# Phase 1 software pipeline: later square and row-maximum stages on ScalarE and VectorE, with the LayerNorm statistics steps reordered

A Trainium2 kernel in raw Bass, reviewed for correctness before it was run.

## The reference

~~~python
import numpy as np
import jax
import jax.numpy as jnp
def _softmax(x, axis=-1):
    return jax.nn.softmax(x, axis=axis)
def _gelu(x):
    return jax.nn.gelu(x, approximate=True)
def _silu(x):
    return jax.nn.silu(x)
def _sigmoid(x):
    return jax.nn.sigmoid(x)
def _layernorm(x, axis=-1, eps=1e-05):
    m = jnp.mean(x, axis=axis, keepdims=True)
    v = jnp.var(x, axis=axis, keepdims=True)
    return (x - m) / jnp.sqrt(v + eps)
def _scatter_add(tgt, idx, src, axis=0):
    return tgt.at[idx].add(src)
def _segment_sum(src, seg, n):
    return jax.ops.segment_sum(src, seg, n)
kernel_name = 'mk_xattn_ffn_d1_seqx_r2_a58471'
def setup_inputs(seed: int=0):
    np.random.seed(seed)
    _w = jnp.asarray
    def _rec_inputs():
        import jax
        import jax.numpy as jnp
        _rk = jax.random.key(seed)
        x = -0.0003929 + 0.9999 * jax.random.normal(jax.random.fold_in(_rk, 1), (4, 2048, 512), jnp.float32)
        _lenS = 2048 - jax.random.randint(jax.random.fold_in(_rk, 7), (4,), 0, max(1, 2048 // 4) + 1, jnp.int32)
        _lenS2 = 77 - jax.random.randint(jax.random.fold_in(_rk, 8), (4,), 0, max(1, 77 // 4) + 1, jnp.int32)
        _ctx_2048P = jax.random.normal(jax.random.fold_in(_rk, 11), (4, 16, 1024), jnp.float32)
        _ctx_2048c = jax.random.dirichlet(jax.random.fold_in(_rk, 511), 0.3 * jnp.ones((16,), jnp.float32), (4, 77))
        _ctx_2048t = jnp.einsum('bsk,bkd->bsd', _ctx_2048c, _ctx_2048P)
        _ctx_2048t = _ctx_2048t * jax.lax.rsqrt(jnp.mean(jnp.square(_ctx_2048t)) + 1e-12) * 0.953939
        ctx_2048 = 4.13588e-05 + 0.999923 * (_ctx_2048t + 0.3 * jax.random.normal(jax.random.fold_in(_rk, 611), (4, 77, 1024), jnp.float32))
        _validS = jnp.arange(2048)[None, :] < _lenS[:, None]
        _validS2 = jnp.arange(77)[None, :] < _lenS2[:, None]
        _causal = jnp.tril(jnp.ones((2048, 2048), dtype=bool))
        mask_BxS2_if0 = jnp.where(jnp.ones((4, 77), dtype=bool), 4, 0).astype(jnp.int32)
        return (x, ctx_2048, mask_BxS2_if0)
    x, ctx_2048, mask_BxS2_if0 = _rec_inputs()
    def _L0_xattn_setup():
        import jax, jax.numpy as jnp
        import numpy as np
        B, L, P = (4, 2048, 512)
        D_MODEL = 512
        D_GLOBAL = 1024
        HEADDIM = 32
        EPSILON = 0.001
        RMS_EPS = 1e-05
        def rmsnorm(x, g, eps=RMS_EPS):
            var = jnp.mean(jnp.square(x), axis=-1, keepdims=True)
            return x * jax.lax.rsqrt(var + eps) * g
        def _hnet_depool(h, h_patch_full, patch_lens):
            h_patch = h_patch_full[..., :D_MODEL]
            bsz, plen = (h_patch.shape[0], h_patch.shape[1])
            seqlen = h.shape[1]
            logp = jnp.full((bsz, plen), -EPSILON, dtype=jnp.float32)
            bidx = jnp.cumsum(patch_lens, axis=1) - 1
            boundary_mask = jnp.zeros((bsz, seqlen), dtype=jnp.int32)
            boundary_mask = boundary_mask.at[jnp.arange(bsz)[:, None], bidx].set(1)
            dt = (-jnp.log(-jnp.expm1(logp))).astype(h_patch.dtype)
            x = h_patch / dt[..., None]
            n_heads = D_MODEL // HEADDIM
            A = -jnp.ones((n_heads,), dtype=jnp.float32)
            bcoef = jnp.exp(logp).astype(h_patch.dtype)
            x4 = x.reshape(bsz, plen, n_heads, HEADDIM)
            a = jnp.exp(dt[:, :, None] * A[None, None, :])
            u = (dt * bcoef)[:, :, None, None] * x4
            a_b = jnp.broadcast_to(a[..., None], u.shape)
            def comb(lft, rgt):
                aL, uL = lft
                aR, uR = rgt
                return (aL * aR, uL * aR + uR)
            _, s = jax.lax.associative_scan(comb, (a_b, u), axis=1)
            depool = s.reshape(bsz, plen, D_MODEL)
            plug = jnp.clip(jnp.cumsum(boundary_mask, axis=1) - 1, 0, plen - 1)
            depool_out = depool[jnp.arange(bsz)[:, None], plug]
            return depool_out + h
        key = jax.random.key(seed)
        k1, k2, k3, k4 = jax.random.split(key, 4)
        embeds = jax.random.normal(k1, (B, L, D_MODEL), dtype=jnp.float32)
        patch_embeds = jax.random.normal(k2, (B, P, D_GLOBAL), dtype=jnp.float32)
        patch_lens = jnp.full((B, P), L // P, dtype=jnp.int64)
        W_in = jax.random.normal(k3, (D_MODEL, D_MODEL), dtype=jnp.float32) * 0.02
        b_in = jnp.zeros((D_MODEL,), dtype=jnp.float32)
        g_res = jnp.ones((D_MODEL,), dtype=jnp.float32)
        g_init = jnp.ones((D_GLOBAL,), dtype=jnp.float32)
        return {'embeds': embeds, 'patch_embeds': patch_embeds, 'patch_lens': patch_lens, 'W_in': W_in, 'b_in': b_in, 'g_res': g_res, 'g_init': g_init}
    _L0_xattn_all = _L0_xattn_setup()
    _L0_xattn_in = {k: v for k, v in _L0_xattn_all.items() if k in ('W_in', 'b_in', 'g_res', 'g_init')}
    del _L0_xattn_all
    def _L0_ffn_setup():
        import jax, jax.numpy as jnp
        import numpy as np
        QMAX = 127.0
        def _ste_round(v):
            return v + jax.lax.stop_gradient(jnp.round(v) - v)
        def _act_fake_quant(x, clip_factor):
            scale = jax.nn.sigmoid(clip_factor) * jnp.max(jnp.abs(x)) / QMAX
            return jnp.clip(_ste_round(x / scale), -QMAX - 1.0, QMAX) * scale
        def _weight_fake_quant(w):
            scale = jnp.max(jnp.abs(w), axis=1, keepdims=True) / QMAX
            return jnp.clip(_ste_round(w / scale), -QMAX - 1.0, QMAX) * scale
        key = jax.random.key(seed)
        k1, k2, k3, k4 = jax.random.split(key, 4)
        B, S, H, I = (8, 4096, 512, 1408)
        return {'x': jax.random.normal(k1, (B, S, H), dtype=jnp.float32), 'clip_x': jnp.full((1,), 4.0, dtype=jnp.float32), 'clip_down': jnp.full((1,), 4.0, dtype=jnp.float32), 'w_gate': jax.random.normal(k2, (I, H), dtype=jnp.float32) * 0.02, 'w_up': jax.random.normal(k3, (I, H), dtype=jnp.float32) * 0.02, 'w_down': jax.random.normal(k4, (H, I), dtype=jnp.float32) * 0.02}
    _L0_ffn_all = _L0_ffn_setup()
    _L0_ffn_in = {k: v for k, v in _L0_ffn_all.items() if k in ('clip_x', 'clip_down', 'w_gate', 'w_up', 'w_down')}
    del _L0_ffn_all
    return {'x': x, 'ctx_2048': ctx_2048, 'mask_BxS2_if0': mask_BxS2_if0, 'L0_xattn_W_in': _L0_xattn_in['W_in'], 'L0_xattn_b_in': _L0_xattn_in['b_in'], 'L0_xattn_g_res': _L0_xattn_in['g_res'], 'L0_xattn_g_init': _L0_xattn_in['g_init'], 'L0_ffn_clip_x': _L0_ffn_in['clip_x'], 'L0_ffn_clip_down': _L0_ffn_in['clip_down'], 'L0_ffn_w_gate': _L0_ffn_in['w_gate'], 'L0_ffn_w_up': _L0_ffn_in['w_up'], 'L0_ffn_w_down': _L0_ffn_in['w_down']}
def reference(x, ctx_2048, mask_BxS2_if0, L0_xattn_W_in, L0_xattn_b_in, L0_xattn_g_res, L0_xattn_g_init, L0_ffn_clip_x, L0_ffn_clip_down, L0_ffn_w_gate, L0_ffn_w_up, L0_ffn_w_down):
    import jax
    import jax.numpy as jnp
    def _L0_xattn_ref(embeds, patch_embeds, patch_lens, W_in, b_in, g_res, g_init):
        import jax, jax.numpy as jnp
        import numpy as np
        B, L, P = (4, 2048, 512)
        D_MODEL = 512
        D_GLOBAL = 1024
        HEADDIM = 32
        EPSILON = 0.001
        RMS_EPS = 1e-05
        def rmsnorm(x, g, eps=RMS_EPS):
            var = jnp.mean(jnp.square(x), axis=-1, keepdims=True)
            return x * jax.lax.rsqrt(var + eps) * g
        def _hnet_depool(h, h_patch_full, patch_lens):
            h_patch = h_patch_full[..., :D_MODEL]
            bsz, plen = (h_patch.shape[0], h_patch.shape[1])
            seqlen = h.shape[1]
            logp = jnp.full((bsz, plen), -EPSILON, dtype=jnp.float32)
            bidx = jnp.cumsum(patch_lens, axis=1) - 1
            boundary_mask = jnp.zeros((bsz, seqlen), dtype=jnp.int32)
            boundary_mask = boundary_mask.at[jnp.arange(bsz)[:, None], bidx].set(1)
            dt = (-jnp.log(-jnp.expm1(logp))).astype(h_patch.dtype)
            x = h_patch / dt[..., None]
            n_heads = D_MODEL // HEADDIM
            A = -jnp.ones((n_heads,), dtype=jnp.float32)
            bcoef = jnp.exp(logp).astype(h_patch.dtype)
            x4 = x.reshape(bsz, plen, n_heads, HEADDIM)
            a = jnp.exp(dt[:, :, None] * A[None, None, :])
            u = (dt * bcoef)[:, :, None, None] * x4
            a_b = jnp.broadcast_to(a[..., None], u.shape)
            def comb(lft, rgt):
                aL, uL = lft
                aR, uR = rgt
                return (aL * aR, uL * aR + uR)
            _, s = jax.lax.associative_scan(comb, (a_b, u), axis=1)
            depool = s.reshape(bsz, plen, D_MODEL)
            plug = jnp.clip(jnp.cumsum(boundary_mask, axis=1) - 1, 0, plen - 1)
            depool_out = depool[jnp.arange(bsz)[:, None], plug]
            return depool_out + h
        h = rmsnorm(embeds, g_res)
        h = jnp.einsum('bld,ed->ble', h, W_in) + b_in
        h_patch = rmsnorm(patch_embeds, g_init)
        return _hnet_depool(h, h_patch, patch_lens)
    def _L0_ffn_ref(x, clip_x, clip_down, w_gate, w_up, w_down):
        import jax, jax.numpy as jnp
        import numpy as np
        QMAX = 127.0
        def _ste_round(v):
            return v + jax.lax.stop_gradient(jnp.round(v) - v)
        def _act_fake_quant(x, clip_factor):
            scale = jax.nn.sigmoid(clip_factor) * jnp.max(jnp.abs(x)) / QMAX
            return jnp.clip(_ste_round(x / scale), -QMAX - 1.0, QMAX) * scale
        def _weight_fake_quant(w):
            scale = jnp.max(jnp.abs(w), axis=1, keepdims=True) / QMAX
            return jnp.clip(_ste_round(w / scale), -QMAX - 1.0, QMAX) * scale
        xq = _act_fake_quant(x, clip_x[0])
        gate = jnp.einsum('bsh,ih->bsi', xq, _weight_fake_quant(w_gate))
        up = jnp.einsum('bsh,ih->bsi', xq, _weight_fake_quant(w_up))
        h = _act_fake_quant(jax.nn.silu(gate) * up, clip_down[0])
        return jnp.einsum('bsi,hi->bsh', h, _weight_fake_quant(w_down))
    x = x + _L0_xattn_ref(_layernorm(x, axis=-1), ctx_2048, mask_BxS2_if0, L0_xattn_W_in, L0_xattn_b_in, L0_xattn_g_res, L0_xattn_g_init)
    x = x + _L0_ffn_ref(_layernorm(x, axis=-1), L0_ffn_clip_x, L0_ffn_clip_down, L0_ffn_w_gate, L0_ffn_w_up, L0_ffn_w_down)
    return x
_drawn_inputs = setup_inputs
def setup_inputs(seed=0):
    import zlib
    import numpy as np
    out = dict(_drawn_inputs(seed))
    spreads = {'L0_xattn_b_in': (0.0, 0.1), 'L0_xattn_g_res': (1.0, 0.2), 'L0_xattn_g_init': (1.0, 0.2)}
    factors = {}
    for name, (base, spread) in spreads.items():
        noise = np.random.default_rng([zlib.crc32(name.encode()), seed]).standard_normal(out[name].shape)
        drawn = base * np.exp(spread * noise) if base else spread * noise
        out[name] = jnp.asarray(drawn.astype(out[name].dtype))
    for name, factor in factors.items():
        out[name] = (out[name] * factor).astype(out[name].dtype)
    return out
~~~

## The kernel before

This version passed the check below.

Parts that the change does not touch are left out, as marked.

~~~python
import math
from contextlib import ExitStack
import numpy as np
import concourse.bass as bass
from concourse import mybir
F32 = mybir.dt.float32
F16 = mybir.dt.float16
BF16 = mybir.dt.bfloat16
I32 = mybir.dt.int32
ALU = mybir.AluOpType
ACT = mybir.ActivationFunctionType
AX = mybir.AxisListType
P = 128
BATCH, SEQ, D = 4, 2048, 512
DG = 1024
NP = 77
INNER = 1408
TILES = BATCH * SEQ // P
GT = 4
GROUPS = TILES // GT
GTOK = GT * P
KC = D // P
IC = INNER // P
PAIRS = GROUPS // 2
PT = 2 * GT
PARTS = ((0, 4), (4, 8), (8, IC))
LN_EPS, RMS_EPS, EPSILON = 1e-5, 1e-5, 1e-3
QMAX = 127.0
MAGIC = 1.5 * 2.0 ** 23
X_UP = 2.0 ** 11
W_TOP = 256.0
HOT = 2.0 ** 15
TAB_TOP = X_UP * W_TOP / HOT
# ... lines 34 to 36 left out
def build(nc, x_in, ctx_in, lens_in, w_in, b_in, g_res, g_init, clip_x, clip_down, w_gate, w_up, w_down, out):
    x_v = x_in.rearrange("b s d -> (b s) d").rearrange("(g p j) d -> g p (j d)", g=GROUPS, p=P)
    out_v = out.rearrange("b s d -> (b s) d").rearrange("(g p j) d -> g p (j d)", g=GROUPS, p=P)
    h_dram = nc.dram_tensor("h_spill", [GROUPS, P, IC * GTOK], F32).ap()
    es = ExitStack()
    with es:
        def sb(name, shape, dt):
            return es.enter_context(nc.sbuf_tensor(name, shape, dt))
        def sem(name):
            return es.enter_context(nc.semaphore(name))
        xs = sb("xs", [P, TILES * D], F32)
        x2 = xs[:, :].rearrange("p (t d) -> p t d", d=D)
        wgu = sb("wgu", [P, 2 * KC * INNER], BF16)
# ... lines 50 to 59 left out
        wlo = view(4096, 4096, F16).rearrange("p (k e) -> p k e", k=KC)
        hot = view(8192, 16384, F16)[0:NP, :].rearrange("q (g p j) -> q g p j", g=GROUPS, j=GT)
        hot_b = view(8192, 16384, F16)[0:NP, :].rearrange("q (b t) -> q b t", b=BATCH)
        tabhi = view(24576, 4096, F16)[0:NP, :].rearrange("q (b e) -> q b e", b=BATCH)
# ... lines 64 to 99 left out
        def small(name, n, dt=F32):
            return sb(name, [P, n], dt)
        nm2 = small("nm2", TILES)
        ssq = small("ssq", TILES)
        msq = small("msq", TILES)
        r2 = small("r2", TILES)
        bq = small("bq", TILES)
        t64 = view(32768, 256, F32)
        wmax = scratch(122624, 4 * (2 * IC + KC), F32)
# ... lines 109 to 119 left out
        nm = small("nm", 2 * GT)
        sum2 = small("sum2", PT)
        sc = small("sc", 24)
        gcol = small("gcol", KC)
# ... lines 124 to 128 left out
        NAMES = ("wtop", "wtop_all", "inv_m", "w_up", "tab_up", "down", "clipx", "clipd", "sigx", "sigd",
# ... lines 130 to 133 left out
        bank = [es.enter_context(nc.psum_tensor(f"bank{i}", [P, 512], F32)) for i in range(8)]
# ... lines 135 to 145 left out
        x_loaded = [sem("x_loaded_even"), sem("x_loaded_odd")]
        (stats_done, aggr_done, var_ready, std_ready, rr_done, norm_ready, xn_done, turned, hi_done, lo_done,
         mm_done, x2_done, mean_done, sq_done, max_done) = [sem(n) for n in (
            "stats_done aggr_done var_ready std_ready rr_done norm_ready xn_done turned hi_done lo_done "
            "mm_done x2_done mean_done sq_done max_done").split()]
        (xvar_ready, xstd_done, xmax_ready, xroot_done, xscale_ready, v_done, rnd_done, xq_done, xq_turned,
# ... lines 152 to 160 left out
        class At:
# ... lines 162 to 164 left out
            def tile(self, off):
                return PT * self.i + off
            def group(self, off):
                return 2 * self.i + off
            def chunk(self, off):
                return 2 * IC * self.i + off
            def col(self, off):
                t = self.tile(off)
                return slice(t, t + 1) if self.static else bass.ds(t, 1)
            def batch(self, off):
                return self.tile(off) // (SEQ // P)
            def loads(self, n):
                return self.i + (n + 1) // 2
            def has(self, off, unit, total):
                return not self.static or 0 <= unit * self.i + off < total
        def pairs(eng, body):
            body(At(0))
            with eng.Fori(1, PAIRS - 1) as i:
                body(At(i))
            body(At(PAIRS - 1))
        @block.sync
        def _(sp):
# ... lines 187 to 203 left out
            def load_x(at):
                for h in range(2):
                    at_least(sp, x_loaded[h], 16 * at.i)
                    sp.dma_start(xs[:, bass.ds(at.group(h) * (GT * D), GT * D)],
                                 x_v[at.group(h), :, :]).then_inc(x_loaded[h], 16)
            load_x(At(0))
            with sp.Fori(1, PAIRS) as i:
                load_x(At(i))
            def store_h(at):
                for h in range(2):
                    if at.static and at.group(h) == GROUPS - 1:
                        continue
                    for p, (c0, c1) in enumerate(PARTS):
# ... lines 217 to 225 left out
            for p in range(3):
                sp.wait_ge(h_stored[p], 16 * (GROUPS - 1))
            sp.wait_ge(up_done, GROUPS * IC)
            for go in load_h(0, 1):
                go()
            def step(at):
                for h in range(2):
                    if at.has(h + 2, 2, GROUPS):
                        for p, go in enumerate(load_h(at.group(h + 1), h)):
                            sp.wait_ge(hr_done, 3 * at.group(h) + p + 1)
                            go()
                    if at.has(h - 1, 2, GROUPS):
                        store_out(at, h - 1)
            def store_out(at, off):
                sp.wait_ge(y_added, 4 * at.group(off) + 4)
                group = GROUPS - 1 if at.static and at.group(off) == 0 else at.group(off - 1)
                sp.dma_start(out_v[group, :, :], xs[:, bass.ds(group * (GT * D), GT * D)]).then_inc(
                    stored[off % 2], 16)
            pairs(sp, step)
            store_out(At(PAIRS), -1)
            for h in range(2):
                sp.wait_ge(stored[h], 16 * PAIRS)
        @block.gpsimd
        def _(pool):
# ... lines 250 to 280 left out
            def add_y(at):
                for m in range(PT):
                    t = TILES - GT + m if at.static and at.group(m // GT) == 0 else at.tile(m - GT)
                    pool.wait_ge(y_scaled, at.tile(m + 1))
# ... lines 285 to 287 left out
        def _(pe):
# ... lines 289 to 329 left out
            def turn(at, off):
                pe.wait_ge(xn_done, at.tile(off + 1))
                at_least(pe, lo_done, at.tile(off - 1))
# ... lines 333 to 336 left out
            def product(at, off):
                z = off % 2
                ps = psO[z][:, :]
                pe.wait_ge(hi_done, at.tile(off + 1))
                at_least(pe, x2_done, at.tile(off - 1))
# ... lines 342 to 348 left out
                pe.wait_ge(lo_done, at.tile(off + 1))
# ... lines 350 to 352 left out
            def phase1(at):
                for m in range(PT):
                    if at.has(m + 1, PT, TILES):
                        turn(at, m + 1)
                    product(at, m)
            turn(At(0), 0)
            pairs(pe, phase1)
            def turn_xq(at, goff, jj):
# ... lines 361 to 367 left out
            def phase2(at):
                for h in range(2):
                    pe.wait_ge(xqT_done, 2 * at.group(h) + 2)
                    for c in range(IC):
# ... lines 372 to 381 left out
                        last.then_inc(up_done, 1)
                        if c in (4, 7) and at.has(h + 1, 2, GROUPS):
                            turn_xq(at, h + 1, (4, 7).index(c))
            turn_xq(At(0), 0, 0)
            turn_xq(At(0), 0, 1)
            pairs(pe, phase2)
            for c in range(KC):
                k = 2 * IC + c
                last = nc.tensor.matmul(bank[4][:, c * P:(c + 1) * P], wscale[:, k:k + 1].to_broadcast([P, P]),
                                        id32[:, :], start=True, stop=True)
            last.then_inc(sdrow_done, 1)
            def phase3(at):
                for h in range(2):
                    if at.static and at.i == 0 and h == 1:
                        pe.wait_ge(sdrow_taken, 1)
                    at_least(pe, y_scaled, at.tile(GT * (h - 1)))
                    for p, (c0, c1) in enumerate(PARTS):
                        pe.wait_ge(hq_done, 3 * at.group(h) + p + 1)
                        for c in range(c0, c1):
                            for j in range(GT):
                                last = nc.tensor.matmul(bank[4 * h + j][:, :], hq[:, c, j * P:(j + 1) * P],
                                                        wdT[:, c, :], start=(c == 0), stop=(c == IC - 1))
                                if c == IC - 1:
                                    last.then_inc(y_summed, 1)
                        if p < 2:
                            last.then_inc(part_used, 1)
            pairs(pe, phase3)
        @block.scalar
        def _(act):
            act.wait_ge(ctx_loaded, 16)
            for b in range(BATCH):
                if b:
                    act.wait_ge(act_step, b)
                nc.scalar.activation(squares, ctx_s[:, b, :], ACT.Square,
                                     accum_out=css[0:NP, b:b + 1]).then_inc(act_step, 1)
            act.wait_ge(act_step, BATCH)
            act.wait_ge(par_in, 6 * 16)
            nc.scalar.activation(s("sigx", 2), s("clipx", 2), ACT.Exp, scale=-1.0).then_inc(clips_exp, 1)
            act.wait_ge(ctx_var, 1)
            nc.scalar.activation(css[0:NP, BATCH:2 * BATCH], css[0:NP, BATCH:2 * BATCH], ACT.Sqrt).then_inc(ctx_std, 1)
            def shift(w):
                act.wait_ge(inv_ready, w + 1)
                raw, tiles = ((raw_g, IC), (raw_u, IC), (raw_d, KC))[w]
                rows = raw.rearrange("p (c d) -> p c d", c=tiles)
                for c in range(tiles):
                    k = w * IC + c
                    last = nc.scalar.activation(rows[:, c, :], rows[:, c, :], ACT.Identity, scale=winv[:, k:k + 1],
                                                bias=magic[:, 0:1])
                last.then_inc(shifted, 1)
            shift(0)
            act.wait_ge(w_scaled, 1)
            nc.scalar.copy(whi.rearrange("p k e -> p (k e)"), wp).then_inc(whi_done, 1)
            act.wait_ge(tab_scaled, 1)
            nc.scalar.copy(tabhi.rearrange("q b e -> q (b e)"), dep).then_inc(tabhi_done, 1)
            shift(1)
            shift(2)
            n = 0
            for w in range(3):
                for c0 in range(0, IC, 2):
                    act.wait_ge(wt_turned, n + 1)
                    m = min(2, IC - c0)
                    ps = bank[6 + n % 2][:, :].bitcast(BF16).rearrange("p (c k i) -> p c k i", c=2, k=KC)
                    if w < 2:
                        to = wguT[:, w, :, c0 * P:(c0 + m) * P].rearrange("p k (c i) -> p c k i", c=m)
                        nc.scalar.copy(to, ps[:, 0:m]).then_inc(wt_taken, 1)
                    else:
                        nc.scalar.copy(wdT[:, c0:c0 + m, :], ps[:, 0:m].rearrange("p c k i -> p c (k i)")
                                       ).then_inc(wt_taken, 1)
                    n += 1
            def normalise(at, off):
                if off % GT == 0:
                    act.wait_ge(norm_ready, at.group(off // GT) + 1)
                at_least(act, turned, at.tile(off - 1))
                z, g = off % 2, off // GT % 2
                c = GT * g + off % GT
                nc.scalar.activation(xn[:, z, :], x2[:, at.tile(off), :], ACT.Identity, scale=rr[:, c:c + 1],
                                     bias=nm[:, c:c + 1]).then_inc(xn_done, 1)
            def high(at, off):
                act.wait_ge(turned, at.tile(off + 1))
                at_least(act, mm_done, at.tile(off - 1))
                z = off % 2
                nc.scalar.copy(hiT[:, z].rearrange("p k n -> p (k n)"), psT[z][:, :]).then_inc(hi_done, 1)
            def squares2(at, off):
                act.wait_ge(mean_done, at.tile(off + 1))
                at_least(act, max_done, at.tile(off - 1))
                t = at.tile(off)
                nc.scalar.activation(psSq[off % 2][:, :], x2[:, t, :], ACT.Square, bias=nm2[:, at.col(off)],
                                     accum_out=ssq[:, at.col(off)]).then_inc(sq_done, 1)
            def root(at, goff):
                z = goff % 2
                act.wait_ge(var_ready, at.group(goff) + 1)
                nc.scalar.activation(vv[:, GT * z:GT * z + GT], vv[:, GT * z:GT * z + GT], ACT.Sqrt
                                     ).then_inc(std_ready, 1)
            def phase1(at):
                for m in range(PT):
                    if at.has(m + 1, PT, TILES):
                        high(at, m + 1)
                    if at.has(m + 2, PT, TILES):
                        normalise(at, m + 2)
                    if at.has(m - 1, PT, TILES):
                        squares2(at, m - 1)
                    if m % GT == 1 and at.has(m // GT + 1, 2, GROUPS):
                        root(at, m // GT + 1)
            root(At(0), 0)
            normalise(At(0), 0)
            normalise(At(0), 1)
            high(At(0), 0)
            pairs(act, phase1)
            squares2(At(PAIRS), -1)
            act.wait_ge(xvar_ready, 1)
            nc.scalar.activation(r2[:, :], t64[:, :], ACT.Sqrt).then_inc(xstd_done, 1)
            act.wait_ge(xmax_ready, 1)
            nc.scalar.activation(s("xmax"), s("xsq_all"), ACT.Sqrt).then_inc(xroot_done, 1)
            act.wait_ge(xscale_ready, 1)
            def scale_x(at, goff, j):
                at_least(act, rnd_done, 2 * at.group(goff) + j // 2)
                off = GT * goff + j
                nc.scalar.activation(v2[:, j % 2, :], x2[:, at.tile(off), :], ACT.Identity, scale=r2[:, at.col(off)],
                                     bias=bq[:, at.col(off)]).then_inc(v_done, 1)
            def take_xqT(at, goff, jj):
                act.wait_ge(xq_turned, 2 * at.group(goff) + jj + 1)
                ps = psX[jj][:, :].bitcast(BF16).rearrange("p (j k n) -> p j k n", j=2, k=KC)
                to = xqT[:, goff % 2, :, 2 * jj * P:2 * (jj + 1) * P].rearrange("p k (j n) -> p j k n", j=2)
                nc.scalar.copy(to, ps).then_inc(xqT_done, 1)
            def phase2(at):
                for h in range(2):
                    for c in range(IC):
                        n = h * IC + c
                        act.wait_ge(gate_done, at.chunk(n + 1))
                        at_least(act, h_done, at.chunk(n - 1))
                        nc.scalar.activation(sil[:, n % 2, :], psG[n % 2][:, :], ACT.Silu, scale=sgu[:, c:c + 1]
                                             ).then_inc(silu_done, 1)
                        if at.has(h + 1, 2, GROUPS):
                            if c in (0, 1, 3, 4):
                                scale_x(at, h + 1, (0, 1, 3, 4).index(c))
                            if c in (6, 9):
                                take_xqT(at, h + 1, (6, 9).index(c))
            for j in range(GT):
                scale_x(At(0), 0, j)
            take_xqT(At(0), 0, 0)
            take_xqT(At(0), 0, 1)
            pairs(act, phase2)
            act.wait_ge(hscale_ready, 1)
            def scale_h(at, h):
                for p, (c0, c1) in enumerate(PARTS):
                    if h % 2 or not (at.static and at.group(h) == 0):
                        act.wait_ge(h_loaded[h % 2][p], 16 * at.loads(h))
                    part = hin[h % 2][:, c0:c1, :].rearrange("p c n -> p (c n)")
                    nc.scalar.activation(part, part, ACT.Identity, scale=s("hinv"), bias=magic[:, 0:1]
                                         ).then_inc(hs_done, 1)
            def phase3(at):
                for h in range(2):
                    if at.has(h + 1, 2, GROUPS):
                        scale_h(at, h + 1)
            scale_h(At(0), 0)
            pairs(act, phase3)
        @block.vector
        def _(dve):
            steps = [0]
            def link(ins):
                steps[0] += 1
                ins.then_inc(dve_step, 1)
                dve.wait_ge(dve_step, steps[0])
            nc.vector.memset(magic[:, :], MAGIC).then_inc(dve_step, 1)
            steps[0] += 1
            dve.wait_ge(par_in, 6 * 16)
            nc.vector.tensor_copy(lens_f[0:NP, :], lens_i[0:NP, :]).then_inc(lens_ready, 1)
            dve.wait_ge(w_turned, 1)
            for k in range(KC):
                last = nc.vector.tensor_scalar(wp[:, k * D:(k + 1) * D], bank[k][:, :], gcol[:, k:k + 1], None,
                                               ALU.mult)
            last.then_inc(w_taken, 1)
            dve.wait_ge(act_step, BATCH)
            nc.vector.tensor_scalar(css[0:NP, BATCH:2 * BATCH], css[0:NP, 0:BATCH], 1.0 / DG, RMS_EPS,
                                    ALU.mult, ALU.add).then_inc(ctx_var, 1)
            dve.wait_ge(w_taken, 1)
            link(nc.vector.tensor_reduce(s("wtop"), wp, AX.X, ALU.max, apply_absolute_value=True))
            dve.wait_ge(ctx_std, 1)
            link(nc.vector.reciprocal(css[0:NP, 2 * BATCH:], css[0:NP, BATCH:2 * BATCH]))
            for b in range(BATCH):
                k = 2 * BATCH + b
                last = nc.vector.scalar_tensor_tensor(ctx_s[:, b, 0:D], ctx_s[:, b, 0:D], css[0:NP, k:k + 1], gi_row,
                                                      ALU.mult, ALU.mult)
            last.then_inc(ctx_normed, 1)
            dve.wait_ge(ends_done, 1)
            width = BATCH + BATCH * NP
            link(nc.vector.tensor_scalar(pos, bank[4][0:NP, 0:width], 1.0, None, ALU.subtract))
            link(nc.vector.tensor_scalar(neg, pos, 0.0, float(SEQ), ALU.is_lt, ALU.mult))
            link(nc.vector.tensor_tensor(pos, pos, neg, ALU.add))
            link(nc.vector.tensor_scalar(neg, pos, 0.0, 2.0 ** 20, ALU.is_lt, ALU.mult))
            link(nc.vector.tensor_tensor(pos, pos, neg, ALU.add))
            for b in range(BATCH):
                at_b = BATCH + b * NP
                link(nc.vector.scalar_tensor_tensor(neg[:, at_b:at_b + NP], pos[:, at_b:at_b + NP], pos[:, b:b + 1],
                                                    low, ALU.is_equal, ALU.mult))
            link(nc.vector.tensor_reduce(first[0:NP, 0:BATCH],
                                         neg[:, BATCH:width].rearrange("q (b r) -> q b r", b=BATCH), AX.X, ALU.max))
            link(nc.vector.tensor_scalar(first[0:NP, 0:BATCH], first[0:NP, 0:BATCH], 0.0, None, ALU.is_equal))
            dve.wait_ge(dep_done, 1)
# ... lines 581 to 596 left out
                link(nc.vector.tensor_reduce(wmax[:, cols], raw.rearrange("p (c d) -> p c d", c=tiles), AX.X, ALU.max,
                                             apply_absolute_value=True))
                link(nc.vector.tensor_scalar(wscale[:, cols], wmax[:, cols], 1.0 / QMAX, None, ALU.mult))
                nc.vector.reciprocal(winv[:, cols], wscale[:, cols]).then_inc(inv_ready, 1)
            def integers(w):
                raw, nat = ((raw_g, nat_g), (raw_u, nat_u), (raw_d, nat_d))[w]
                dve.wait_ge(shifted, w + 1)
                if w:
                    dve.wait_ge(nat_ready, w)
                nc.vector.tensor_scalar(nat, raw, MAGIC, QMAX, ALU.subtract, ALU.min).then_inc(nat_ready, 1)
            row_scales(0)
            dve.wait_ge(reduced, 1)
            link(nc.vector.reciprocal(s("inv_m"), s("wtop_all")))
            link(nc.vector.tensor_scalar(s("w_up"), s("inv_m"), W_TOP, None, ALU.mult))
            nc.vector.tensor_scalar(s("down"), s("wtop_all"), 1.0 / (X_UP * W_TOP), None, ALU.mult)
            link(nc.vector.tensor_scalar(s("tab_up"), s("inv_m"), TAB_TOP, None, ALU.mult))
            nc.vector.tensor_scalar(wp, wp, s("w_up"), None, ALU.mult).then_inc(w_scaled, 1)
            nc.vector.tensor_scalar(dep, dep, s("tab_up")[0:NP, :], None, ALU.mult).then_inc(tab_scaled, 1)
            row_scales(1)
            row_scales(2)
            for b in range(BATCH):
                if b:
                    dve.wait_ge(counted, b)
                nc.vector.tensor_scalar(ge, iota_t, pos[:, b:b + 1], first[0:NP, b:b + 1], ALU.is_ge, ALU.mult
                                        ).then_inc(ge_ready, 1)
                if b == 0:
                    integers(0)
                dve.wait_ge(counted, b + 1)
                for c in range(SEQ // 512):
                    last = nc.vector.tensor_scalar(hot_b[:, b, c * 512:(c + 1) * 512], bank[c][0:NP, :], 1.0,
                                                   pcol[0:NP, :], ALU.max, ALU.is_equal)
                last.then_inc(hot_done, 1)
                dve.wait_ge(hot_done, b + 1)
                nc.vector.tensor_scalar(hot_b[:, b, :], hot_b[:, b, :], HOT, None, ALU.mult)
            dve.wait_ge(whi_done, 1)
            nc.vector.tensor_tensor(wlo.rearrange("p k e -> p (k e)"), wp, whi.rearrange("p k e -> p (k e)"),
                                    ALU.subtract)
            dve.wait_ge(tabhi_done, 1)
            nc.vector.tensor_tensor(tablo.rearrange("q b e -> q (b e)"), dep, tabhi.rearrange("q b e -> q (b e)"),
                                    ALU.subtract)
            integers(1)
            integers(2)
            dve.wait_ge(nat_ready, 3)
            nc.vector.memset(s("tmp"), 0.0).then_inc(scratch_free, 1)
            def bn(at, off):
                if off % GT == 0:
                    dve.wait_ge(x_loaded[off // GT % 2], 16 * at.loads(off // GT + 1))
                nc.vector.bn_stats(stv[:, off // GT % 2, off % GT, :], x2[:, at.tile(off), :]).then_inc(stats_done, 1)
            def gather(at, goff):
                z = goff % 2
                for j in range(GT):
                    nc.vector.bn_aggr(mvv[:, z, j, :], stv[:, z, j, :]).then_inc(aggr_done, 1)
                dve.wait_ge(aggr_done, at.tile(GT * goff + GT))
                nc.vector.tensor_scalar(vv[:, GT * z:GT * z + GT], mvv[:, z, :, 1], (1.0 + RMS_EPS) / X_UP ** 2,
                                        LN_EPS * RMS_EPS / X_UP ** 2, ALU.mult, ALU.add).then_inc(var_ready, 1)
            def inverse(at, goff):
                z = goff % 2
                c = slice(GT * z, GT * z + GT)
                dve.wait_ge(std_ready, at.group(goff) + 1)
                nc.vector.reciprocal(rr[:, c], vv[:, c]).then_inc(rr_done, 1)
                dve.wait_ge(rr_done, at.group(goff) + 1)
                nc.vector.scalar_tensor_tensor(nm[:, c], mvv[:, z, :, 0], -1.0, rr[:, c], ALU.mult, ALU.mult
                                               ).then_inc(norm_ready, 1)
            def low_part(at, off):
                z = off % 2
                dve.wait_ge(hi_done, at.tile(off + 1))
                at_least(dve, mm_done, at.tile(off - 1))
                nc.vector.tensor_tensor(loT[:, z].rearrange("p k n -> p (k n)"), psT[z][:, :],
                                        hiT[:, z].rearrange("p k n -> p (k n)"), ALU.subtract).then_inc(lo_done, 1)
            def residual(at, off):
                dve.wait_ge(mm_done, at.tile(off + 1))
                t = at.tile(off)
                nc.vector.scalar_tensor_tensor(x2[:, t, :], psO[off % 2][:, :], s("down"), x2[:, t, :], ALU.mult,
                                               ALU.add, accum_out=sum2[:, off % PT:off % PT + 1]).then_inc(x2_done, 1)
            def mean(at, off):
                dve.wait_ge(x2_done, at.tile(off + 1))
                nc.vector.tensor_scalar(nm2[:, at.col(off)], sum2[:, off % PT:off % PT + 1], -1.0 / D, None, ALU.mult
                                        ).then_inc(mean_done, 1)
            def largest(at, off):
                dve.wait_ge(sq_done, at.tile(off + 1))
                nc.vector.tensor_reduce(msq[:, at.col(off)], psSq[off % 2][:, :], AX.X, ALU.max).then_inc(max_done, 1)
            def phase1(at):
                for m in range(PT):
                    j, goff = m % GT, m // GT + 1
                    if j == 2 and at.has(goff, 2, GROUPS):
                        inverse(at, goff)
                    if at.has(m + 1, PT, TILES):
                        low_part(at, m + 1)
                    if at.has(m - 1, PT, TILES):
                        residual(at, m - 1)
                    if at.has(m - 2, PT, TILES):
                        largest(at, m - 2)
                    if j < 2 and at.has(goff, 2, GROUPS):
                        bn(at, GT * goff + 2 * j)
                        bn(at, GT * goff + 2 * j + 1)
                    if j == 1 and at.has(goff, 2, GROUPS):
                        dve.wait_ge(stats_done, at.tile(GT * goff + GT))
                    if at.has(m - 1, PT, TILES):
                        mean(at, m - 1)
                    if j == 1 and at.has(goff, 2, GROUPS):
                        gather(at, goff)
            for j in range(GT):
                bn(At(0), j)
            dve.wait_ge(stats_done, GT)
            gather(At(0), 0)
            inverse(At(0), 0)
            low_part(At(0), 0)
            pairs(dve, phase1)
            end = At(PAIRS)
            residual(end, -1)
            mean(end, -1)
            largest(end, -2)
            largest(end, -1)
            dve.wait_ge(max_done, TILES)
            nc.vector.tensor_scalar(t64[:, :], ssq[:, :], 1.0 / D, LN_EPS, ALU.mult, ALU.add).then_inc(xvar_ready, 1)
            dve.wait_ge(xvar_ready, 1)
            link(nc.vector.reciprocal(bq[:, :], t64[:, :]))
            link(nc.vector.tensor_tensor(bq[:, :], bq[:, :], msq[:, :], ALU.mult))
            nc.vector.tensor_reduce(s("xsq"), bq[:, :], AX.X, ALU.max).then_inc(to_reduce, 1)
            def newton(root, square, tmp):
                link(nc.vector.reciprocal(tmp, root))
                link(nc.vector.tensor_tensor(tmp, tmp, square, ALU.mult))
                link(nc.vector.tensor_tensor(tmp, tmp, root, ALU.add))
                link(nc.vector.tensor_scalar(root, tmp, 0.5, None, ALU.mult))
            dve.wait_ge(xstd_done, 1)
            dve.wait_ge(to_reduce, 2)
            newton(r2[:, :], t64[:, :], bq[:, :])
            dve.wait_ge(reduced, 2)
            nc.vector.tensor_scalar(s("xsq_all"), s("xsq_all"), 1e-30, None, ALU.max).then_inc(xmax_ready, 1)
            link(nc.vector.reciprocal(bq[:, :], r2[:, :]))
            dve.wait_ge(xroot_done, 1)
            newton(s("xmax"), s("xsq_all"), s("tmp"))
            link(nc.vector.tensor_tensor(s("xscale"), s("xmax"), s("sigx"), ALU.mult))
            link(nc.vector.reciprocal(s("xinv"), s("xscale")))
            link(nc.vector.tensor_scalar(r2[:, :], bq[:, :], s("xinv"), None, ALU.mult))
            link(nc.vector.tensor_scalar(sgu[:, :], wscale[:, 0:2 * IC], s("xscale"), None, ALU.mult))
            nc.vector.tensor_tensor(bq[:, :], nm2[:, :], r2[:, :], ALU.mult).then_inc(xscale_ready, 1)
            def round_x(at, goff, jj):
                n = 2 * at.group(goff) + jj
                dve.wait_ge(v_done, 2 * n + 2)
                at_least(dve, xq_turned, n - 1)
                part = xq[:, 2 * jj:2 * jj + 2, :]
                nc.vector.tensor_scalar(part, v2, MAGIC, MAGIC, ALU.add, ALU.subtract).then_inc(rnd_done, 1)
                dve.wait_ge(rnd_done, n + 1)
                nc.vector.tensor_scalar(part, part, QMAX, -QMAX - 1.0, ALU.min, ALU.max).then_inc(xq_done, 1)
            def largest_h(at, n):
                dve.wait_ge(h_done, at.chunk(n + 1))
                nc.vector.tensor_reduce(hm[:, n:n + 1], h2[:, n % IC, :], AX.X, ALU.max, apply_absolute_value=True
                                        ).then_inc(hmax_done, 1)
            def phase2(at):
                for h in range(2):
                    for c in range(IC):
                        n = h * IC + c
                        for p, (c0, _) in enumerate(PARTS):
                            if c == c0:
                                at_least(dve, h_stored[p], 16 * at.group(h))
                        dve.wait_ge(silu_done, at.chunk(n + 1))
                        dve.wait_ge(up_done, at.chunk(n + 1))
                        nc.vector.scalar_tensor_tensor(h2[:, c, :], psU[n % 2][:, :], sgu[:, IC + c:IC + c + 1],
                                                       sil[:, n % 2, :], ALU.mult, ALU.mult).then_inc(h_done, 1)
                        if c in (2, 5) and at.has(h + 1, 2, GROUPS):
                            round_x(at, h + 1, (2, 5).index(c))
                        if n:
                            largest_h(at, n - 1)
                largest_h(at, 2 * IC - 1)
                dve.wait_ge(hmax_done, at.chunk(2 * IC))
                nc.vector.tensor_tensor(hrun[:, :], hrun[:, :], hm[:, :], ALU.max).then_inc(hrun_done, 1)
            round_x(At(0), 0, 0)
            round_x(At(0), 0, 1)
            pairs(dve, phase2)
            dve.wait_ge(hrun_done, PAIRS)
            nc.vector.tensor_reduce(s("hmax"), hrun[:, :], AX.X, ALU.max).then_inc(to_reduce, 1)
            dve.wait_ge(reduced, 3)
            link(nc.vector.tensor_tensor(s("hscale"), s("hmax_all"), s("sigd"), ALU.mult))
            nc.vector.reciprocal(s("hinv"), s("hscale")).then_inc(hscale_ready, 1)
            dve.wait_ge(sdrow_done, 1)
            nc.vector.tensor_copy(sdrow, bank[4][:, :]).then_inc(sdrow_taken, 1)
            def round_h(at, h):
                for p, (c0, c1) in enumerate(PARTS):
                    n = 3 * at.group(h) + p
                    dve.wait_ge(hs_done, n + 1)
                    if p < 2:
                        at_least(dve, part_used, 2 * at.group(h - 1) + p + 1)
                    else:
                        at_least(dve, y_summed, at.tile(GT * h))
                    part = hq[:, c0:c1, :].rearrange("p c n -> p (c n)")
                    nc.vector.tensor_scalar(part, hin[h % 2][:, c0:c1, :].rearrange("p c n -> p (c n)"), MAGIC, QMAX,
                                            ALU.subtract, ALU.min).then_inc(hr_done, 1)
                    dve.wait_ge(hr_done, n + 1)
                    nc.vector.tensor_scalar(part, part, -QMAX - 1.0, None, ALU.max).then_inc(hq_done, 1)
            def scale_y(at, off):
                for j in range(GT):
                    dve.wait_ge(y_summed, at.tile(GT * off + j + 1))
                    at_least(dve, y_added, at.tile(GT * (off - 1) + j + 1))
                    nc.vector.scalar_tensor_tensor(ys[:, j, :], bank[4 * (off % 2) + j][:, :], s("hscale"),
                                                   sdrow, ALU.mult, ALU.mult).then_inc(y_scaled, 1)
            def phase3(at):
                for h in range(2):
                    if at.has(h - 1, 2, GROUPS):
                        scale_y(at, h - 1)
                    if at.has(h + 1, 2, GROUPS):
                        round_h(at, h + 1)
            round_h(At(0), 0)
            pairs(dve, phase3)
            scale_y(At(PAIRS), -1)
INPUTS = ("x", "ctx_2048", "mask_BxS2_if0", "L0_xattn_W_in", "L0_xattn_b_in", "L0_xattn_g_res", "L0_xattn_g_init",
          "L0_ffn_clip_x", "L0_ffn_clip_down", "L0_ffn_w_gate", "L0_ffn_w_up", "L0_ffn_w_down")
def kernel(**inputs):
# ... lines 805 to 810 left out
    for name in INPUTS:
        a = np.ascontiguousarray(inputs[name])
        arrays[name] = a
        args.append(nc.dram_tensor(name, a.shape, mybir.dt.from_np(a.dtype), kind="ExternalInput").ap())
    out = nc.dram_tensor("out", (BATCH, SEQ, D), mybir.dt.float32, kind="ExternalOutput").ap()
# ... lines 816 to 819 left out
~~~

## The change

The change deepens the phase 1 pipeline so that neither ScalarE nor VectorE waits for a result the other has only just started. ScalarE squares tile m-2 instead of m-1, and VectorE takes the row maximum of tile m-3 instead of m-2, with matching drain calls after the loop. On VectorE the two `bn_stats` calls of a step are placed on either side of `mean`, so `mean` finds its `residual` finished. The wait for the statistics moves next to the delayed `largest`, just before `gather` combines them.

~~~diff
--- before.py
+++ after.py
@@ -477,17 +477,18 @@
                     if at.has(m + 1, PT, TILES):
                         high(at, m + 1)
                     if at.has(m + 2, PT, TILES):
                         normalise(at, m + 2)
-                    if at.has(m - 1, PT, TILES):
-                        squares2(at, m - 1)
+                    if at.has(m - 2, PT, TILES):
+                        squares2(at, m - 2)
                     if m % GT == 1 and at.has(m // GT + 1, 2, GROUPS):
                         root(at, m // GT + 1)
             root(At(0), 0)
             normalise(At(0), 0)
             normalise(At(0), 1)
             high(At(0), 0)
             pairs(act, phase1)
+            squares2(At(PAIRS), -2)
             squares2(At(PAIRS), -1)
             act.wait_ge(xvar_ready, 1)
             nc.scalar.activation(r2[:, :], t64[:, :], ACT.Sqrt).then_inc(xstd_done, 1)
             act.wait_ge(xmax_ready, 1)
@@ -683,17 +684,18 @@
                     if at.has(m + 1, PT, TILES):
                         low_part(at, m + 1)
                     if at.has(m - 1, PT, TILES):
                         residual(at, m - 1)
-                    if at.has(m - 2, PT, TILES):
-                        largest(at, m - 2)
                     if j < 2 and at.has(goff, 2, GROUPS):
                         bn(at, GT * goff + 2 * j)
-                        bn(at, GT * goff + 2 * j + 1)
-                    if j == 1 and at.has(goff, 2, GROUPS):
-                        dve.wait_ge(stats_done, at.tile(GT * goff + GT))
                     if at.has(m - 1, PT, TILES):
                         mean(at, m - 1)
+                    if j < 2 and at.has(goff, 2, GROUPS):
+                        bn(at, GT * goff + 2 * j + 1)
+                    if at.has(m - 3, PT, TILES):
+                        if j == 1 and at.has(goff, 2, GROUPS):
+                            dve.wait_ge(stats_done, at.tile(GT * goff + GT))
+                        largest(at, m - 3)
                     if j == 1 and at.has(goff, 2, GROUPS):
                         gather(at, goff)
             for j in range(GT):
                 bn(At(0), j)
@@ -704,8 +706,9 @@
             pairs(dve, phase1)
             end = At(PAIRS)
             residual(end, -1)
             mean(end, -1)
+            largest(end, -3)
             largest(end, -2)
             largest(end, -1)
             dve.wait_ge(max_done, TILES)
             nc.vector.tensor_scalar(t64[:, :], ssq[:, :], 1.0 / D, LN_EPS, ALU.mult, ALU.add).then_inc(xvar_ready, 1)
~~~

## The check

The check is the build for the chip, then a run in the instruction-level simulator with its race detector on. The run must end, and the outputs must be finite and agree with the reference within bounds. The ways it can end:

A. it passes
B. a data race: two accesses to the same memory (SBUF, PSUM or DRAM) that nothing orders, a PSUM bank conflict among them
C. a semaphore race: a wait that different increments can meet, or an increment or clear that is not ordered with a wait and can change what the wait sees
D. deadlock or hang: instructions wait on each other for ever, whether the build finds the cycle, the simulator stops, or the run times out
E. NaN or inf turns up in an output or on the way
F. wrong values: finite, but they differ from the reference by more than the check allows
G. a read of memory that was never written or still holds another tile's data, or an access out of bounds
H. the build refuses the kernel: no space, an operand or instruction that the hardware rules do not allow, or a check of the builder such as low-precision accumulation
I. the chip stops the program with an error

## The review, before the run

**psSq banks.** ScalarE writes `psSq[off % 2]` in `squares2`, and VectorE reads it in `largest`. The read is ordered by `dve.wait_ge(sq_done, at.tile(off + 1))`. Reuse is ordered by `at_least(act, max_done, at.tile(off - 1))`, which means the maximum of tile off-2 is finished. Both conditions name tiles, so the new lags keep them valid. Parity also holds: -2 and -3 index banks 0 and 1, matching tiles 8i-2 and 8i-3.

**Deadlock.** ScalarE step m needs `mean(m-2)` and `largest(m-4)`, both from VectorE step m-1. VectorE step m needs `squares2(m-3)`, from ScalarE step m-1. `root` at step 1 needs the `gather` of VectorE step 1, which follows `largest(-2)`, fed by ScalarE step 0. `inverse` at step 2 needs the `root` of step 1. There is no cycle.

**Drain counts.** The last trip has i = 7. ScalarE ends on tile 61, then -2 and -1 give 62 and 63. VectorE ends on tile 60, then -3, -2 and -1 give 61, 62 and 63. `squares2` of tile 63 needs `max_done >= 62`, which `largest(end, -3)` supplies. `max_done` reaches 64, so `dve.wait_ge(max_done, TILES)` is met.

**sum2, nm2, x2.** `mean` keeps its own `x2_done` wait. `squares2` waits for `mean_done`, so `nm2` and the updated x2 tile are ready. `sum2` has eight slots, which covers the longer lag.

**Indices.** In the dynamic loop i starts at 1, so 8i-3 is at least 5. The static trip is guarded by `has`.

**stv, the least trusted place.** `bn` writes `stv[:, z, j, :]` and `bn_aggr` in `gather` reads it, both on VectorE. The old code ordered them whenever `j == 1 and at.has(goff, 2, GROUPS)`, which is the condition of `gather` itself. The wait `dve.wait_ge(stats_done, at.tile(GT * goff + GT))` is now nested under `if at.has(m - 3, PT, TILES)`, a condition that belongs to `largest`.

Take `phase1(At(0))`, m = 1. Here j = 1 and goff = 1, and `at.has(-2, 8, 64)` on a static trip tests 0 <= -2, which is false. The wait for `stats_done >= 8` is not emitted, yet `gather(at, 1)` is.

The VectorE order around it is:
- step 0: `bn(4)`, `bn(5)`
- step 1: `residual(0)`, `bn(6)`, `mean(0)`, `bn(7)`, then four `bn_aggr`

The last wait before the reads is `x2_done >= 1` in `mean(0)`. It covers `residual(0)` and, with in-order completion, `bn(4)` and `bn(5)`. It says nothing about `bn(6)`, issued after `residual(0)`, or `bn(7)`, issued after the wait. The aggregates for j = 2 and j = 3 therefore read `stv[:, 1, 2, :]` and `stv[:, 1, 3, :]` with no semaphore after their writers. The `aggr_done` wait comes after those reads.

Program order does not close this. The Trainium skill's page "VectorE: DVE Perf Modes" says the drain between operations does not make a same-engine read-after-write safe, and that a semaphore is needed. The kernel follows that rule elsewhere, with `link` and with `dve.wait_ge(stats_done, GT)` before `gather(At(0), 0)`.

Other trips are sound. At i = 0, m = 5, `has(2)` is true. In the dynamic loop `has` is always true. On the last trip m = 1 gives tile 54. One trip is enough for the race detector.

**Other failure kinds.** In-order simulated execution would probably yield correct statistics, so wrong values or NaN are less likely than a race report. No shapes, dtypes or allocations changed, so a build refusal is unlikely.

Chances: A 5%, B 88%, C 1%, D 2%, E 1%, F 1%, G 1%, H 1%, I 0%.

Forecast: B

## The result

The version failed with a data race.

~~~text
RaceCondition: Single-core race (core 0)
READ(st) without proper synchronization with prior op WRITE(st) which is DVE instruction #97, but this READ is only synchronized with DVE instructions through #96.
Prior Instruction I-3783 : DVE BNStats out=[dt.float32@st_set+36:[[48, 128], [1, 6]]] in=[dt.float32@xs_set+3072:[[32768, 128], [1, 512]]]  update:S[stats_done]++1
Current Instruction I-3789 : DVE BNStatsAggregate out=[dt.float32@mv_set+12:[[16, 128], [1, 2]]] in=[dt.float32@st_set+36:[[48, 128], [1, 6]]]  update:S[aggr_done]++1
~~~

## The repair

A later version passed the same check. Against the failing version:

~~~diff
--- before.py
+++ after.py
@@ -685,21 +685,21 @@
                         low_part(at, m + 1)
                     if at.has(m - 1, PT, TILES):
                         residual(at, m - 1)
                     if j < 2 and at.has(goff, 2, GROUPS):
                         bn(at, GT * goff + 2 * j)
                     if at.has(m - 1, PT, TILES):
                         mean(at, m - 1)
                     if j < 2 and at.has(goff, 2, GROUPS):
                         bn(at, GT * goff + 2 * j + 1)
+                    if j == 1 and at.has(goff, 2, GROUPS):
+                        dve.wait_ge(stats_done, at.tile(GT * goff + GT))
                     if at.has(m - 3, PT, TILES):
-                        if j == 1 and at.has(goff, 2, GROUPS):
-                            dve.wait_ge(stats_done, at.tile(GT * goff + GT))
                         largest(at, m - 3)
                     if j == 1 and at.has(goff, 2, GROUPS):
                         gather(at, goff)
             for j in range(GT):
                 bn(At(0), j)
             dve.wait_ge(stats_done, GT)
             gather(At(0), 0)
             inverse(At(0), 0)
             low_part(At(0), 0)
~~~

## Why

The cause is a wait placed under the wrong condition. In `phase1`, `gather` runs when `j == 1 and at.has(goff, 2, GROUPS)`. The wait that protects its reads, `dve.wait_ge(stats_done, at.tile(GT * goff + GT))`, was moved inside `if at.has(m - 3, PT, TILES):`. That outer condition belongs to `largest(at, m - 3)`. It asks whether a tile three steps back exists, which has no bearing on the statistics.

The two conditions part in the first trip, `body(At(0))`, at m = 1. There j = 1 and goff = 1. The test `at.has(1, 2, GROUPS)` is true, so `gather(at, 1)` is emitted. The test `at.has(-2, PT, TILES)` on a static trip asks `0 <= -2`, which is false, so the wait for `stats_done >= 8` is not emitted. In the `Fori` trips `has` is always true. At m = 5 of the first trip the offset m - 3 is 2, and on the last trip at m = 1 it names tile 54, so the wait is present in those places.

The tool's operands point to this trip. The BNStats input is `xs_set+3072`, and 3072 / 512 is tile 6. Only `At(0)` hands `bn` tile 6 as `GT * goff + 2 * j` with goff = 1 and j = 1. Its output offset is 36. With 24 elements per z and 6 per j, that is z = 1, j = 2. The aggregate's output offset 12 is likewise z = 1, j = 2, at 8 per z and 2 per j.

VectorE's order in that step is `low_part(2)`, `residual(0)`, `bn(6)`, `mean(0)`, `bn(7)`, and then four `bn_aggr`. The last wait before the aggregates is `dve.wait_ge(x2_done, at.tile(off + 1))` in `mean(0)`. It covers everything up to `residual(0)`, which stands directly before `bn(6)`. This matches the report: the writer is instruction #97, and the read is synchronised only through #96.

The aggregates for j = 0 and j = 1 read what `bn(4)` and `bn(5)` wrote, and those come before `residual(0)`. So j = 2 is the first read that nothing covers. The pair `bn(7)` and the j = 3 aggregate has the same gap, though the message names only the first pair.

The repair moves the wait out of the `m - 3` test and gives it exactly the condition of `gather`. At m = 1 of `At(0)` it now waits for 8. Four increments come from the priming `bn` calls and four from `bn(4)` to `bn(7)`, all issued earlier on the same engine, so the wait can be met. This is a true ordering of writers before readers, so it cures the fault and does not merely silence the check. It covers j = 3 as well.

The other parts of the change did not have to be undone. The `squares2` shift to m - 2, the `largest` shift to m - 3, the added drain calls and the placing of `mean` between the two `bn` calls all remain in the version that passed.

The evidence does not settle what numbers the failing version would have produced, because the run ended at the race report.

## On a chip

Possible but not shown. The Trainium skill's "VectorE: DVE Perf Modes" records stale same-engine reads between two consecutive operations with no semaphore, and also says that one intervening VectorE operation removed the staleness in the measured cases. Here at least three VectorE operations lie between each `bn_stats` and its own `bn_aggr`, so a chip may well return right values; `bn_stats` itself was not among the measured operations, so nothing shown guarantees this order.

## The review in hindsight

The forecast was right, and the cause, the trip and the instructions agree with the report. The deciding step was to compare the condition around the wait with the condition around `gather`, and then to put numbers into `at.has(-2, 8, 64)` for the static first trip. The review also predicted the limit of the existing ordering: the wait in `mean(0)` covers `residual(0)` but not `bn(6)`.

Two statements were loose. The review cites the skill page as saying "that a semaphore is needed". The page attributes that treatment to the compiler, and lists one intervening operation as another thing that removed the measured staleness. This matters for harm on a chip, though not for the race detector.

The line "`sum2` has eight slots, which covers the longer lag" rests on a lag that did not change. `sum2` is written by `residual(at, m - 1)` and read by `mean(at, m - 1)`, both still in the same step. What `squares2` now reads a step later is `nm2` and the x2 tile, and both have a place for every tile.

## What to carry to other kernels

When a wait is moved in a software pipeline, compare the condition that emits the wait with the condition that emits the read it protects; the first must hold wherever the second does, unless something else, such as an earlier wait, already orders the read. Evaluate both with real numbers on the peeled first and last trips, since the guards of stages with different lags can disagree there while agreeing in the steady loop. Do not count program order on VectorE as the ordering: in this run the race detector refused a VectorE read of an earlier VectorE write that no wait covered.
